# A change to a kernel

A Trainium2 kernel in raw Bass. Each change is traced through the code before it is run; then its result is given, and at the end why.

## The inputs

From the reference program:

~~~python
kernel_name = 'mk_gnn_preln_d4_gnn_r32_57c94d'
~~~

The reference program's inputs, by name, type and shape:

~~~text
x: float32 [3125, 64]
src: int32 [50000]
dst: int32 [50000]
edge_attr_16: float32 [50000, 16]
edge_attr_3: float32 [50000, 3]
edge_weight: float32 [50000]
L0_gnn_We: float32 [16, 64]
L0_gnn_be: float32 [64]
L0_gnn_W1: float32 [64, 64]
L0_gnn_b1: float32 [64]
L0_gnn_W2: float32 [64, 64]
L0_gnn_b2: float32 [64]
L2_gnn_W_node: float32 [3, 64, 64]
L2_gnn_W_e1: float32 [3, 3, 64]
L2_gnn_b_e1: float32 [3, 64]
L2_gnn_W_e2: float32 [3, 64, 64]
L2_gnn_b_e2: float32 [3, 64]
L2_gnn_Wa1: float32 [3, 131, 64]
L2_gnn_ba1: float32 [3, 64]
L2_gnn_Wa2: float32 [3, 64, 1]
L2_gnn_ba2: float32 [3, 1]
L2_gnn_bias: float32 [3, 64]
L2_gnn_ln_g: float32 [3, 64]
L2_gnn_ln_b: float32 [3, 64]
L3_gnn_W: float32 [64, 128]
L3_gnn_bn_gamma: float32 [64]
L3_gnn_bn_beta: float32 [64]
L3_gnn_bn_mean: float32 [64]
L3_gnn_bn_var: float32 [64]
~~~

## The kernel

This version passes the check below. Parts that the changes do not touch are left out, as marked.

~~~python
from contextlib import ExitStack
import concourse.bass as bass
from concourse import mybir
F32 = mybir.dt.float32
BF16 = mybir.dt.bfloat16
F16 = mybir.dt.float16
I16 = mybir.dt.int16
I32 = mybir.dt.int32
ALU = mybir.AluOpType
ACT = mybir.ActivationFunctionType
AX_X = mybir.AxisListType.X
N, E, D = 3125, 50000, 64
LO, HI = 125, 25
EP, EJ = 125, 400
DA, DB = 16, 3
T = 416
K = 4
U = 8
CH = 4
UC = U // CH
CT = K * UC
BODY = K * U
NB = T // BODY
assert NB * BODY == T and T >= E // 128 + HI
R = 4
STEPS, ALPHA = 10, 0.1
LAYERS = 3
LN_EPS = 1e-5
C = 24
C_ATT3, C_ONE, C_W, C_KEY, C_OTHER = DA, DA + DB, DA + DB + 1, DA + DB + 2, DA + DB + 3
C2, C2_KEY, C2_OTHER = 4, 0, 1
# ... lines 32 to 34 left out
ROUND = 12582912.0
# ... lines 36 to 47 left out
assert NR + NG * GB == HI
SEGS = (BINS, HI, HI)
SEG_AT = (0, BINS, BINS + HI)
BUCKETS = sum(SEGS)
# ... lines 52 to 57 stand in the diff
               We, be, W1, b1, W2, b2,
               W_node, W_e1, b_e1, W_e2, b_e2, Wa1, ba1, Wa2, ba2, bias2, ln_g, ln_b,
               W3, bn_gamma, bn_beta, bn_mean, bn_var, out):
    with ExitStack() as ctx:
        def sb(name, shape, dt=F32):
            return ctx.enter_context(nc.sbuf_tensor(name, shape, dt))
        def sem(name):
            return ctx.enter_context(nc.semaphore(name))
# ... lines 66 to 72 left out
        iota_row_b = sb("iota_row_b", [128, 128], BF16)
# ... lines 74 to 76 left out
        ident_b = sb("ident_b", [128, 128], BF16)
        before = sb("before", [128, 128])
        ones = sb("ones", [128, 128])
# ... lines 80 to 87 stand in the diff
        stage = sb("stage", [EP, 2, SG, C])
        stage_at = sb("stage_at", [EP, 2, SG], I32)
        xs = sb("xs", [LO, HI, D])
        hs = sb("hs", [LO, HI, D])
        hs2 = sb("hs2", [LO, HI, D])
        fs = sb("fs", [LO, HI, D])
        t1 = sb("t1", [LO, HI, D])
        t2 = sb("t2", [LO, HI, D])
# ... lines 96 to 99 left out
        deg = sb("deg", [LO, 2, HI])
# ... lines 101 to 108 left out
        wz = sb("wz", [K * C, K, D])
        wt = sb("wt", [K * C, K // 2, 2 * D])
        we2 = sb("we2", [128, 2 * D])
# ... lines 112 to 118 left out
        biasr = sb("biasr", [LO, D])
# ... lines 120 to 129 left out
        arena = sb("arena", [128, WORDS])
        used = [0]
        def carve(shape, dt=F32):
            n = 1
            for d in shape[1:]:
                n *= d
            w = -(-n // 2) if dt in (BF16, F16) else n
            assert used[0] + w <= WORDS, (used[0], w)
            a = arena[0:shape[0], used[0]:used[0] + w]
            used[0] += w
            if dt != F32:
                a = a.bitcast(dt)[:, 0:n]
            if len(shape) > 2:
                names = "abcd"[:len(shape) - 1]
                a = a.rearrange(f"p ({' '.join(names)}) -> p {' '.join(names)}",
                                **{x: d for x, d in zip(names, shape[1:])})
            return a
# ... lines 147 to 164 left out
        bin_of = carve([1, T3])
        turn_of = carve([1, T3])
# ... lines 167 to 191 left out
        pay = carve([128, CH, CT, C])
# ... lines 193 to 213 stand in the diff
        kept_last = carve([128, HI, LO])
# ... lines 215 to 220 left out
        hT = carve([D, PB, 128])
# ... lines 222 to 231 stand in the diff
        ohT_ps = ps[:, 6, 128:128 + K * 64].bitcast(BF16).rearrange("p (k e) -> p k e", k=K)
# ... lines 233 to 236 left out
        dve_step = sem("dve_step")
# ... lines 238 to 240 left out
        node_ready = sem("node_ready")
        table_in = sem("table_in")
        local_ready = sem("local_ready")
        pay_in = [sem(f"pay_in{c}") for c in range(CH)]
        at_ready = sem("at_ready")
        gathered = [sem(f"gathered{u}") for u in range(U)]
        slots_free = sem("slots_free")
        acc_done = sem("acc_done")
        acc_read = sem("acc_read")
        oh_ready = sem("oh_ready")
        tr_ready = sem("tr_ready")
        payT_ready = sem("payT_ready")
# ... lines 253 to 263 stand in the diff
        hid_ready = sem("hid_ready")
        zr_ready = sem("zr_ready")
        logit_ready = sem("logit_ready")
        att_ready = sem("att_ready")
# ... lines 268 to 305 left out
        turned = sem("turned")
# ... lines 307 to 342 left out
        def of(array, v):
            return array[:, v % R]
        block = ctx.enter_context(nc.Block())
        @block.sync
        def _(sp):
            sp.dma_start(key_i[:, 1, :], dst.rearrange("(p j) -> p j", p=EP)).then_inc(loaded0, 16)
            sp.dma_start(key_i[:, 0, :], src.rearrange("(p j) -> p j", p=EP)).then_inc(loaded0, 16)
            for to, frm in loads:
                sp.dma_start(to, frm).then_inc(loaded, 16)
# ... lines 352 to 355 left out
            for to, frm in block_loads:
                sp.dma_start(to, frm).then_inc(loaded, 16)
# ... lines 358 to 367 left out
            def write_table(to, frm, n):
                sp.wait_ge(node_ready, n + 1)
                sp.dma_start(to, frm).then_inc(table_in, 16)
            def stream(ep, frm, to):
                view = frm.rearrange("(p t) c -> p t c", p=128)
                with sp.Fori(0, NB) as i:
                    m = ep * NB + i
                    for c in range(CH):
                        sp.wait_ge(slots_free, m * U + (c + 1) * UC)
                        sp.dma_start(to[:, c, :, :], view[:, bass.ds(i * BODY + c * CT, CT), :]).then_inc(pay_in[c], 16)
# ... lines 378 to 385 left out
            sp.wait_ge(acc_done, 1)
# ... lines 387 to 396 left out
            with sp.Fori(0, LAYERS) as l:
                sp.wait_ge(layer_w_free, l + 1)
                for to, frm in layer_loads(l):
                    sp.dma_start(to, frm).then_inc(layer_w, 16)
# ... lines 401 to 406 left out
            sp.wait_ge(node_ready, EP_L3 + 2)
            sp.dma_start(out.rearrange("(p h) d -> p h d", p=LO), xs[:]).then_inc(out_done, 16)
            sp.wait_ge(out_done, 16)
        @block.gpsimd
        def _(pool):
# ... lines 412 to 451 left out
            def gather(ep, p, c_other, frm, width):
                hold(pool, table_in, 16 * (ep + 1))
                with pool.Fori(0, NB) as i:
                    m = ep * NB + i
                    for c in range(CH):
                        pool.wait_ge(pay_in[c], 16 * (m + 1))
# ... lines 458 to 460 left out
                        for u in range(c * U // CH, (c + 1) * U // CH):
                            for k in range(K):
                                j = (u * K + k) % CT
                                nc.gpsimd.indirect_dma_start(
                                    rows[:, u, k, 0:width], None, frm,
                                    bass.IndirectOffsetOnAxis(ap=at[:, c, j:j + 1], axis=0)).then_inc(gathered[u], 16)
# ... lines 467 to 479 left out
        def _(v):
            done = [0]
            def link(ins):
                done[0] += 1
                ins.then_inc(dve_step, 1)
                v.wait_ge(dve_step, done[0])
# ... lines 486 to 494 left out
            def over_hi(a):
                return a.unsqueeze(1).to_broadcast([LO, HI, D])
# ... lines 497 to 537 left out
            for s in range(3):
                with v.Fori(0, SEGS[s] // Q) as i:
                    lk = steps(v, 1, i)
# ... lines 541 to 590 left out
            nc.vector.tensor_scalar(hs[:], t1[:], 0.0, None, ALU.max).then_inc(node_ready, 1)
# ... lines 592 to 598 left out
            for r in range(2):
# ... lines 600 to 605 left out
                if r == 0:
                    sums = ps[0:1, 5:7, 0:T3 // 2]
                    two = "p (b t) -> p b t"
                    link(nc.vector.tensor_scalar(bin_of.rearrange(two, b=2), sums, -1.0, None, ALU.add))
                    link(nc.vector.tensor_scalar(turn_of, bin_of, 1.0 / EV, -(0.5 - 0.5 / EV), ALU.mult, ALU.add))
                    link(nc.vector.tensor_scalar(turn_of, turn_of, ROUND, None, ALU.add))
                    link(nc.vector.tensor_scalar(turn_of, turn_of, -ROUND, None, ALU.add))
                    link(nc.vector.scalar_tensor_tensor(turn_of, turn_of, -float(EV), bin_of, ALU.mult, ALU.add))
# ... lines 614 to 622 stand in the diff
            v.wait_ge(bin_loaded, 16)
# ... lines 624 to 626 left out
            for part in range(3):
                link(nc.vector.tensor_copy(wpart, w_rest))
                ins = nc.vector.tensor_copy(scal[:, :, 2 + part], wpart)
                if part < 2:
                    ins = nc.vector.tensor_tensor(w_rest, w_rest, wpart, ALU.subtract)
# ... lines 632 to 634 left out
            with v.Fori(0, T3 // BS) as i:
                nc.vector.tensor_copy(sc, scal[:, bass.ds(i * BS, BS), :]).then_inc(dve_step, 1)
                v.wait_ge(dve_step, i * 2 + (start + 1))
                for k in range(BS):
                    v.wait_ge(built, i * BS + (k + 1))
                    for part in range(3):
                        nc.vector.tensor_scalar(lhs[:, k, part, :], iota_row_b[:], sc[:, k, 0:1], sc[:, k, 2 + part:3 + part],
                                                ALU.is_equal, ALU.mult)
                    nc.vector.tensor_scalar(rhs[:, k, :], iota_col_h[:], sc[:, k, 1:2], None, ALU.is_equal).then_inc(op_ready, 1)
# ... lines 644 to 704 stand in the diff
            with v.Fori(0, NP) as i:
                v.wait_ge(proj_done, i + 2)
                y = ps[0:LO, 2, 0:PB * D].rearrange("p (k d) -> p k d", k=PB)
                nc.vector.tensor_tensor(t1[:, bass.ds(i * PB, PB), :], y, b2r[:].unsqueeze(1).to_broadcast([LO, PB, D]),
# ... lines 709 to 712 left out
            nc.vector.tensor_scalar(inv_deg[:], deg[:], 1e-30, None, ALU.max).then_inc(sqrt_in, 1)
# ... lines 714 to 726 left out
            def next_h(n, first, count, h, h_next):
                bl = bass.ds(first, count)
                sums = ps[0:LO, 7, 0:count * 2 * D].rearrange("p (k c) -> p k c", k=count)
                v.wait_ge(turned, n + 3)
                nc.vector.tensor_tensor(t2[:, bl, :], h[:, bl, :], sums[:, :, 0:D], ALU.add).then_inc(dve_step, 1)
                v.wait_ge(dve_step, n * 2 + (start + 1))
                nc.vector.tensor_tensor(t2[:, bl, :], t2[:, bl, :], sums[:, :, D:2 * D], ALU.add).then_inc(turned_read, 1)
# ... lines 734 to 737 left out
                nc.vector.tensor_tensor(h_next[:, bl, :], t1[:, bl, :], fs[:, bl, :], ALU.add).then_inc(h_ready, 1)
            with v.Fori(0, STEPS // 2) as s2:
                for half, (h, h_next) in enumerate(((hs, hs2), (hs2, hs))):
                    with v.Fori(0, CG - 1) as c:
                        next_h((s2 * 2 + half) * CG + c, c * CB, CB, h, h_next)
                    next_h((s2 * 2 + half) * CG + (CG - 1), (CG - 1) * CB, 1, h, h_next)
            done[0] += 2 * STEPS * CG
# ... lines 745 to 750 stand in the diff
            with v.Fori(0, LAYERS) as l:
                ln = [0]
                lstart = done[0]
                def lk(ins):
                    ln[0] += 1
                    ins.then_inc(dve_step, 1)
                    v.wait_ge(dve_step, l * COUNT + (lstart + ln[0]))
# ... lines 758 to 766 left out
                with v.Fori(0, NP) as i:
                    q = (l + 1) * NP + i
                    v.wait_ge(proj_done, q + 2)
                    y = flat[0:LO, 0:PB * 256].rearrange("p (k c) -> p k c", k=PB)
                    bl = bass.ds(i * PB, PB)
                    nc.vector.tensor_tensor(tab2[:, bl, 0:D], y[:, :, 0:D], be2r[:].unsqueeze(1).to_broadcast([LO, PB, D]), ALU.add)
                    nc.vector.tensor_copy(tab2[:, bl, D:2 * D], y[:, :, D:2 * D])
# ... lines 774 to 810 stand in the diff
                lk(nc.vector.tensor_tensor(t2[:], t2[:], over_hi(lnbr[:]), ALU.add))
                lk(nc.vector.tensor_scalar(t2[:], t2[:], floor[:, 0:1], None, ALU.max))
                lk(nc.vector.tensor_tensor(hs[:], hs[:], t2[:], ALU.add))
                v.sem_inc(layer_w_free, 1)
                for _ in range(COUNT - ln[0]):
                    lk(nc.vector.memset(rstd[:, 0:1], 0.0))
# ... lines 817 to 822 left out
            v.wait_ge(sqrt_out, 6 + LAYERS)
# ... lines 824 to 832 left out
            v.wait_ge(w_mm, 2 * LAYERS + 1)
            link(nc.vector.tensor_copy(w3T[:], ps[0:D, 7, 0:2 * D]))
            v.sem_inc(hs_ready, 1)
            with v.Fori(0, NP) as i:
                v.wait_ge(proj_done, i + (LAYERS + 1) * NP + 2)
                y = flat[0:LO, 0:PB * 256].rearrange("p (k c) -> p k c", k=PB)
                bl = bass.ds(i * PB, PB)
                nc.vector.tensor_tensor(t2[:, bl, :], y[:, :, 0:D], bnr[:, 1, :].unsqueeze(1).to_broadcast([LO, PB, D]), ALU.add)
# ... lines 841 to 868 stand in the diff
                a.wait_ge(sqrt_in, n + 1)
                nc.scalar.activation(to, frm, ACT.Sqrt).then_inc(sqrt_out, 1)
# ... lines 871 to 879 left out
            nc.scalar.copy(bin_rows[:, :, C3_W], wgt).then_inc(made_rows, 1)
# ... lines 881 to 888 left out
            nc.scalar.copy(dst_f[:], key[:, 1, :]).then_inc(made_rows, 1)
            root(rstd[:], var[:], 0)
            a.wait_ge(blk_ready, 1)
            with a.Fori(0, CG) as c:
                with a.Fori(0, HI // EV) as i:
                    m = c * (HI // EV) + i
                    for g in range(EV):
# ... lines 896 to 898 left out
                        nc.scalar.activation(ev[:, g, :], ps[:, g, 0:CW], ACT.Copy,
                                             accum_out=deg_bins[:, bass.ds(m * EV + g, 1)]).then_inc(ev_ready, 1)
                        a.wait_ge(ev_ready, m * EV + (g + 1))
                        nc.scalar.copy(ps[:, g, 0:CW], zeros[:]).then_inc(bank_free, 1)
                        a.dma_start(dense[bass.ds(c, 1), :, bass.ds(i * EV + g, 1), :].rearrange("o p b w -> (o p) (b w)"),
                                    ev[:, g, :]).then_inc(ev_out[g], 16)
            def payload(m, v_, bank):
# ... lines 906 to 925 stand in the diff
                    nc.scalar.copy(st[:], hs[:, bass.ds(i * PB, PB), :]).then_inc(st_ready, 1)
                    a.wait_ge(stT_done, q + 1)
                    a.wait_ge(proj_done, q + 1)
                    tp = flat[0:D, 4 * 512:4 * 512 + PB * 128].rearrange("p (k c) -> p k c", k=PB)
                    nc.scalar.copy(hT[:, :, 0:LO], tp[:, :, 0:LO]).then_inc(hT_ready, 1)
# ... lines 931 to 938 left out
            def take(n, to, frm):
                a.wait_ge(turned, n + 1)
                nc.scalar.copy(to, frm).then_inc(oT_ready, 1)
            with a.Fori(0, STEPS) as s:
# ... lines 943 to 945 left out
                        take(s * CG + i * 2 + p, oT[:, p, :], ps[:, p, 0:CW])
# ... lines 947 to 981 stand in the diff
            nc.scalar.activation(bnc[:, 1:2], bnc[:, 1:2], ACT.Sqrt)
            nc.scalar.activation(bnr[:, 3, :], bnr[:, 3, :], ACT.Sqrt).then_inc(sqrt_out, 1)
            a.wait_ge(hs_ready, 2 + LAYERS)
            project(1 + LAYERS, False)
            def turn3(i, u, before, more):
                m = i + EP_L3 * NB
                def prepare(v_):
                    a.wait_ge(slots_free, m * U + (v_ + U - R + 1))
                    a.wait_ge(ohT_done, (i + LAYERS * NB) * U + (v_ + 1))
                    nc.scalar.copy(of(ohT, v_), ohT_ps).then_inc(ohT_ready, 1)
                if before == 0:
# ... lines 993 to 1005 stand in the diff
                return nc.tensor.matmul(to, lhsT, rhs, start=start, stop=stop, skip_group_check=True)
            pe.sem_inc(proj_done, 1)
            pe.sem_inc(turned, 2)
# ... lines 1009 to 1011 left out
            mm(ps[0:EP, 7, BUCKETS:2 * BUCKETS], ones[0:EP, 0:EP], cnt).then_inc(prefixed, 1)
# ... lines 1013 to 1026 left out
            def load4(at_, lowest, highest):
                _, values = nc.values_load_multi_w_load_instructions(at_, engines=(pe.engine,), min_val=lowest, max_val=highest)
                return values
            with pe.Fori(0, T3 // BS) as i:
                for k in range(BS):
                    if k % 4 == 0:
                        banks = load4(bank_of[0:1, bass.ds(i * BS + k, 4)], 0, (EV - 1) * 512)
                        needs = load4(need[0:1, bass.ds(i * BS + k, 4)], 1, BINS)
                    pe.wait_ge(op_ready, i * BS + (k + 1))
                    hold(pe, bank_free, needs[k % 4])
                    for part in range(3):
# ... lines 1038 to 1074 stand in the diff
                if more:
                    turn_payload(i, u + 1, 6 + (u + 1) % 2)
                pe.wait_ge(payT_ready, i * U + (u + 1))
                if before == 2:
# ... lines 1079 to 1093 stand in the diff
                hold(pe, st_ready, q + 1)
                for k in range(PB):
                    ins = nc.tensor.transpose(flat[0:D, 4 * 512 + k * 128:4 * 512 + k * 128 + LO], st[:, k, :], ident[0:LO, 0:LO])
# ... lines 1097 to 1099 left out
            with pe.Fori(0, NP) as i:
                turn_blocks(0, i)
                mm(ps[0:D, 0, :].rearrange("p (k c) -> p k c", c=128)[:, :, 0:LO], w1s[:], hT[:, 0:4, 0:LO])
                mm(ps[0:D, 1, 0:LO], w1s[:], hT[:, 4, 0:LO]).then_inc(mlp_done, 1)
# ... lines 1104 to 1111 left out
            def turn(n, frm, count):
# ... lines 1113 to 1116 left out
                ins.then_inc(turned, 1)
# ... lines 1118 to 1145 left out
            def project(ph, w, width):
                with pe.Fori(0, NP) as i:
                    turn_blocks(ph, i)
                    for k in range(PB):
                        ins = mm(flat[0:LO, k * 256:k * 256 + width], hT[:, k, 0:LO], w[:, 0:width])
                    ins.then_inc(proj_done, 1)
# ... lines 1152 to 1165 stand in the diff
                nc.tensor.transpose(ps[0:D, 7, 0:D], wn[:], ident[0:D, 0:D]).then_inc(w_mm, 1)
                hold(pe, w_prep, l + 1)
                mm(ps[0:D, 7, 128:128 + 2 * D], wnT[:], wa1[:].rearrange("p s d -> p (s d)")).then_inc(w_mm, 1)
                hold(pe, hs_ready, l + 2)
                project(l + 1, wcat, 3 * D)
# ... lines 1171 to 1177 stand in the diff
                    def hidden(v_):
                        pe.wait_ge(payT_ready, m * U + (v_ + 1))
                        for q in range(K // 2):
# ... lines 1181 to 1186 stand in the diff
                    pe.wait_ge(ohT_ready, n1 + 1)
# ... lines 1188 to 1205 stand in the diff
                ins = nc.tensor.transpose(ps[0:D, 7, h * D:(h + 1) * D], w3d[:, h, :], ident[0:D, 0:D])
            ins.then_inc(w_mm, 1)
            pe.wait_ge(hs_ready, LAYERS + 2)
            project(LAYERS + 1, w3T, 2 * D)
# ... lines 1210 to 1231 stand in the diff
        'L2_gnn_W_node', 'L2_gnn_W_e1', 'L2_gnn_b_e1', 'L2_gnn_W_e2', 'L2_gnn_b_e2', 'L2_gnn_Wa1', 'L2_gnn_ba1',
# ... lines 1233 to 1253 left out
~~~

## The check

Each version is built for the chip and then run in the instruction-level simulator with its race detector on. The run must end, and the outputs must be finite and agree with the reference within bounds. A version can fail by a data race, a semaphore race, a deadlock, NaN or inf, wrong values, a read of memory that it has not written, or a refusal by the build. The simulator fills memory that was never written with NaN and refuses most reads of bytes that still belong to an earlier tile.

## Change 1, to the kernel above

~~~diff
--- before.py
+++ after.py
@@ -52,6 +52,9 @@
 SEG_T = (T3, T, T)
 Q = 5
 EP_L0, EP_L2, EP_L3 = 0, 1, 1 + LAYERS
+AB, AP, MW = 7, 68, 96
+assert (AB - 1) * AP + MW <= 512 and 4 * AB >= HI and AP > D
+ACC_LAST = (HI - 1) // AB * 512 + (HI - 1) % AB * AP
 PB = 5
 NP = HI // PB
 def gnn_kernel(nc, x, src, dst, edge_attr_16, edge_attr_3, edge_weight,
@@ -80,8 +83,8 @@
         ones_b = sb("ones_b", [128, EJ], BF16)
         zeros = sb("zeros", [128, CW])
         zeros_b = sb("zeros_b", [128, 512], BF16)
-        blk = sb("blk", [1, 2, T], I32)
-        blk_id = sb("blk_id", [1, T], I32)
+        acc_at = sb("acc_at", [1, 2, T], I32)
+        tab_at = sb("tab_at", [1, 2, T], I32)
         lo_src = sb("lo_src", [EP, EJ])
         dst_f = sb("dst_f", [EP, EJ])
         pos_src = sb("pos_src", [EP, EJ], I32)
@@ -193,21 +196,18 @@
         pay2 = carve([128, CH, CT, C2])
         at = carve([128, CH, CT], I32)
         rows = carve([128, U, K, 2 * D])
-        oh = carve([128, R, K, 128], BF16)
+        oh = carve([128, R, K, 128])
+        ohb = carve([128, R, K, 128], BF16)
         ohT = carve([128, R, K, 128], BF16)
-        wb = carve([128, CH, 3, CT], BF16)
-        w_left = carve([128, CH, CT])
         payT = carve([K * C, R, 128])
         hid = carve([128, R, K // 2, 128])
         s1 = carve([128, R, 2, K, D])
         zr = carve([128, R, K, D])
         logit = carve([128, R, K])
         att = carve([128, R, K])
-        msg = carve([128, R, K, D])
-        left = carve([128, R, K, D])
-        mb = carve([128, R, 3, K, D], BF16)
+        msg = carve([128, R, K, MW])
         tab2 = carve([LO, HI, 2 * D])
-        local_b = carve([LO, 3, HI, D], BF16)
+        local_b = carve([LO, HI, 3, D], BF16)
         assert used[0] <= (CG - 1) * NR * CW + HI * LO
         used[0] = 0
         kept = carve([128, CG - 1, NR, CW])
@@ -222,10 +222,18 @@
         uT = carve([D, PB, 128])
         ps = ctx.enter_context(nc.psum_tensor("ps", [128, 8, 512], F32))
         flat = ps[:].rearrange("p b c -> p (b c)")
-        acc = flat[:, 0:HI * D]
-        acc3 = acc[0:LO, :].rearrange("p (h d) -> p h d", d=D)
+        FB = HI // AB
+        acc_full = ps[0:LO, 0:FB, 0:AB * AP].rearrange("p g (b c) -> p g b c", b=AB)
+        acc_rest = ps[0:LO, FB, 0:(HI - FB * AB) * AP].rearrange("p (b c) -> p b c", c=AP)
+        def in_full(a):
+            return a[:, 0:FB * AB].rearrange("p (g b) d -> p g b d", g=FB)
+        def in_rest(a):
+            return a[:, FB * AB:HI]
         def lin(u):
-            return ps[:, 4 + u % 2, :].rearrange("p (s k d) -> p s k d", s=2, k=K)
+            return ps[:, 4 + u % 2, 0:K * D].rearrange("p (k d) -> p k d", k=K)
+        LT = 3 * D
+        local_ps = ps[:, 4:6, 0:2 * LT].rearrange("p q (k s d) -> p q k s d", k=2, s=3)
+        edge_ps = ps[:, 4:6, 2 * LT:2 * LT + 2 * D].rearrange("p q (k d) -> p q k d", k=2)
         def payT_ps(bank):
             return ps[0:K * C, bank, 0:128]
         hid_ps = ps[:, 7, 0:256].rearrange("p (q e) -> p q e", q=K // 2)
@@ -253,11 +261,8 @@
         lin_ready = sem("lin_ready")
         sum_ready = sem("sum_ready")
         msg_ready = sem("msg_ready")
-        w_step = sem("w_step")
-        m0_ready = sem("m0_ready")
-        left_ready = sem("left_ready")
-        m1_ready = sem("m1_ready")
-        m2_ready = sem("m2_ready")
+        add_a = sem("add_a")
+        add_b = sem("add_b")
         ohT_done = sem("ohT_done")
         ohT_ready = sem("ohT_ready")
         hid_done = sem("hid_done")
@@ -614,9 +619,14 @@
                     link(nc.vector.tensor_scalar(bank_of, turn_of, 512.0, None, ALU.mult))
                     link(nc.vector.tensor_scalar(need, bin_of, 1.0, None, ALU.add))
                 else:
-                    link(nc.vector.tensor_scalar(blk[:, 1, :], ps[0:1, 5, 0:T], float(D), -float(D), ALU.mult, ALU.add))
-                    link(nc.vector.tensor_scalar(blk_id[:], ps[0:1, 5, 0:T], 3.0, float(HI * D - 3), ALU.mult, ALU.add))
-                    link(nc.vector.tensor_scalar(blk[:, 0, :], ps[0:1, 6, 0:T], float(D), -float(D), ALU.mult, ALU.add))
+                    for side, bank in ((1, 5), (0, 6)):
+                        block_of, bank_no = bin_of[:, 0:T], turn_of[:, 0:T]
+                        link(nc.vector.tensor_scalar(block_of, ps[0:1, bank, 0:T], -1.0, None, ALU.add))
+                        link(nc.vector.tensor_scalar(tab_at[:, side, :], block_of, float(3 * D), None, ALU.mult))
+                        link(nc.vector.tensor_scalar(bank_no, block_of, 1.0 / AB, -(0.5 - 0.5 / AB), ALU.mult, ALU.add))
+                        link(nc.vector.tensor_scalar(bank_no, bank_no, ROUND, None, ALU.add))
+                        link(nc.vector.tensor_scalar(bank_no, bank_no, -ROUND, float(512 - AB * AP), ALU.add, ALU.mult))
+                        link(nc.vector.scalar_tensor_tensor(acc_at[:, side, :], block_of, float(AP), bank_no, ALU.mult, ALU.add))
             link(nc.vector.tensor_scalar(bin_end[:, 0:BINS - 1], tsum[0:1, 1:BINS], float(BS), None, ALU.add))
             link(nc.vector.memset(bin_end[:, BINS - 1:BINS], T3 + BS))
             v.sem_inc(blk_ready, 1)
@@ -644,61 +654,52 @@
                 v.sem_inc(dve_step, 1)
                 v.wait_ge(op_ready, (i + 1) * BS)
             done[0] += 2 * (T3 // BS)
-            def one_hots(m, v_, p, c_key, split_weights=False):
+            def one_hots(m, v_, p, c_key, weights, turned):
                 c = v_ % U // UC
                 if v_ % UC == 0:
                     v.wait_ge(pay_in[c], 16 * (m + (v_ // U + 1)))
-                    if split_weights:
-                        w, x = p[:, c, :, C_W], (m * CH + v_ // UC) * 3
-                        nc.vector.tensor_copy(wb[:, c, 0, :], w).then_inc(w_step, 1)
-                        v.wait_ge(w_step, x + 1)
-                        nc.vector.tensor_tensor(w_left[:, c, :], w, wb[:, c, 0, :], ALU.subtract).then_inc(w_step, 1)
-                        v.wait_ge(w_step, x + 2)
-                        nc.vector.tensor_copy(wb[:, c, 1, :], w_left[:, c, :]).then_inc(w_step, 1)
-                        v.wait_ge(w_step, x + 3)
-                        nc.vector.tensor_tensor(wb[:, c, 2, :], w_left[:, c, :], wb[:, c, 1, :], ALU.subtract)
                 v.wait_ge(slots_free, m * U + (v_ + U - R + 1))
+                j0 = v_ * K % CT
+                if weights:
+                    nc.vector.tensor_copy(of(msg, v_)[:, :, D], p[:, c, j0:j0 + K, C_W])
                 for k in range(K):
-                    j = (v_ * K + k) % CT
-                    ins = nc.vector.tensor_scalar(of(oh, v_)[:, k, :], iota_row_b[:], p[:, c, j, c_key:c_key + 1], None, ALU.is_equal)
+                    key_at = p[:, c, j0 + k, c_key:c_key + 1]
+                    if turned:
+                        nc.vector.tensor_scalar(of(ohb, v_)[:, k, :], iota_row_b[:], key_at, None, ALU.is_equal)
+                    ins = nc.vector.tensor_scalar(of(oh, v_)[:, k, :], iota_row_b[:], key_at, None, ALU.is_equal)
                 ins.then_inc(oh_ready, 1)
-            def add_rows(m, v_, halves):
+            def by_two(a):
+                return a.rearrange("p (q k) d -> p q k d", q=2)
+            def add_local_rows(m, v_, n1, edge):
                 v.wait_ge(lin_ready, m * U + (v_ + 1))
                 v.wait_ge(gathered[v_ % U], 16 * K * (m + 1))
-                if halves == 2:
-                    nc.vector.tensor_tensor(of(s1, v_), lin(v_), rows[:, v_ % U].rearrange("p k (s d) -> p s k d", s=2),
-                                            ALU.add).then_inc(sum_ready, 1)
-                else:
-                    nc.vector.tensor_tensor(of(s1, v_)[:, 0], lin(v_)[:, 0], rows[:, v_ % U, :, 0:D], ALU.add).then_inc(sum_ready, 1)
-            def take_first(m, v_, relu):
-                v.wait_ge(m0_ready, m * U + (v_ + 1))
-                if relu:
-                    nc.vector.scalar_tensor_tensor(of(left, v_), of(s1, v_)[:, 0], 0.0, of(mb, v_)[:, 0], ALU.max,
-                                                   ALU.subtract).then_inc(left_ready, 1)
-                else:
-                    nc.vector.tensor_tensor(of(left, v_), of(msg, v_), of(mb, v_)[:, 0], ALU.subtract).then_inc(left_ready, 1)
-            def third_part(m, v_):
-                v.wait_ge(m1_ready, m * U + (v_ + 1))
-                nc.vector.tensor_tensor(of(mb, v_)[:, 2], of(left, v_), of(mb, v_)[:, 1], ALU.subtract).then_inc(m2_ready, 1)
+                to, at_ = (1, D) if edge else (0, 0)
+                sums = by_two(of(s1, v_)[:, to])
+                nc.vector.tensor_tensor(sums, local_ps[:, :, :, 0], by_two(rows[:, v_ % U, :, at_:at_ + D]), ALU.add).then_inc(add_a, 1)
+                if edge:
+                    nc.vector.tensor_tensor(by_two(of(s1, v_)[:, 0]), edge_ps, by_two(rows[:, v_ % U, :, 0:D]), ALU.add)
+                v.wait_ge(add_a, n1 + 1)
+                nc.vector.tensor_tensor(sums, sums, local_ps[:, :, :, 1], ALU.add).then_inc(add_b, 1)
+                v.wait_ge(add_b, n1 + 1)
+                nc.vector.tensor_tensor(sums, sums, local_ps[:, :, :, 2], ALU.add).then_inc(sum_ready, 1)
+            v.wait_ge(pay_in[0], 16)
+            link(nc.vector.memset(msg, 0.0))
             def turn0(i, u, before, more):
                 if before == 0:
-                    one_hots(i, u, pay, C_KEY, True)
+                    one_hots(i, u, pay, C_KEY, True, False)
                 if more:
-                    one_hots(i, u + 1, pay, C_KEY, True)
-                if before:
-                    take_first(i, u - 1, True)
-                add_rows(i, u, 1)
-                if before:
-                    third_part(i, u - 1)
+                    one_hots(i, u + 1, pay, C_KEY, True, False)
+                v.wait_ge(lin_ready, i * U + (u + 1))
+                v.wait_ge(gathered[u], 16 * K * (i + 1))
+                nc.vector.tensor_tensor(of(s1, u)[:, 0], lin(u), rows[:, u, :, 0:D], ALU.add).then_inc(sum_ready, 1)
             over_units(v, turn0)
-            take_first(NB - 1, U - 1, True)
-            third_part(NB - 1, U - 1)
             v.wait_ge(acc_done, 1)
             v.wait_ge(bank_free, EV + BINS)
             nc.vector.tensor_reduce(deg[:, 0, :], deg_bins[0:LO, :].rearrange("p (c h) -> p h c", c=CG), AX_X, ALU.add)
-            nc.vector.tensor_reduce(deg[:, 1, :], flat[0:LO, HI * D:HI * D + 3 * HI].rearrange("p (h s) -> p h s", s=3),
-                                    AX_X, ALU.add)
-            nc.vector.tensor_tensor(hs[:], hs[:], acc3, ALU.add).then_inc(acc_read, 1)
+            nc.vector.tensor_copy(deg[:, 1, 0:FB * AB].rearrange("p (g b) -> p g b", g=FB), acc_full[:, :, :, D])
+            nc.vector.tensor_copy(deg[:, 1, FB * AB:HI], acc_rest[:, :, D])
+            nc.vector.tensor_tensor(in_full(hs), in_full(hs), acc_full[:, :, :, 0:D], ALU.add)
+            nc.vector.tensor_tensor(in_rest(hs), in_rest(hs), acc_rest[:, :, 0:D], ALU.add).then_inc(acc_read, 1)
             v.wait_ge(acc_read, 1)
             v.sem_inc(hs_ready, 1)
             link(nc.vector.tensor_scalar(deg[:], deg[:], 1.0, None, ALU.add))
@@ -745,6 +746,7 @@
             v.wait_ge(h_ready, CG * (STEPS + 1))
             link(nc.vector.tensor_tensor(t1[:], t2[:], over_d(last_in[:]), ALU.mult))
             link(nc.vector.tensor_tensor(xs[:], xs[:], t1[:], ALU.add))
+            link(nc.vector.memset(msg, 0.0))
             layer_norm(link, xs[:], t1[:], t2[:], 3)
             link(nc.vector.tensor_scalar(hs[:], t1[:], 0.0, None, ALU.max))
             COUNT = 16 + LN_LINKS
@@ -774,37 +776,38 @@
                     nc.vector.tensor_copy(t1[:, bl, :], y[:, :, 2 * D:3 * D]).then_inc(proj_read, 1)
                 v.wait_ge(proj_read, (l + 2) * NP + 1)
                 v.sem_inc(node_ready, 1)
-                lk(nc.vector.tensor_copy(local_b[:, 0], t1[:]))
-                lk(nc.vector.tensor_tensor(t1[:], t1[:], local_b[:, 0], ALU.subtract))
-                lk(nc.vector.tensor_copy(local_b[:, 1], t1[:]))
-                lk(nc.vector.tensor_tensor(t1[:], t1[:], local_b[:, 1], ALU.subtract))
-                lk(nc.vector.tensor_copy(local_b[:, 2], t1[:]))
+                lk(nc.vector.tensor_copy(local_b[:, :, 0], t1[:]))
+                lk(nc.vector.tensor_tensor(t1[:], t1[:], local_b[:, :, 0], ALU.subtract))
+                lk(nc.vector.tensor_copy(local_b[:, :, 1], t1[:]))
+                lk(nc.vector.tensor_tensor(t1[:], t1[:], local_b[:, :, 1], ALU.subtract))
+                lk(nc.vector.tensor_copy(local_b[:, :, 2], t1[:]))
                 v.sem_inc(local_ready, 1)
+                def message(m, v_, n1):
+                    v.wait_ge(att_ready, n1 + 1)
+                    nc.vector.tensor_tensor(of(msg, v_)[:, :, 0:D], of(s1, v_)[:, 0], of(att, v_).unsqueeze(2).to_broadcast([128, K, D]),
+                                            ALU.mult).then_inc(msg_ready, 1)
                 def turn2(i, u, before, more):
                     m = (l + EP_L2) * NB + i
-                    n = (l * NB + i) * U + u
+                    n1 = (l * NB + i) * U + u
                     if before == 0:
-                        one_hots(m, u, pay, C_KEY)
+                        one_hots(m, u, pay, C_KEY, False, True)
                     if more:
-                        one_hots(m, u + 1, pay, C_KEY)
-                    add_rows(m, u, 2)
+                        one_hots(m, u + 1, pay, C_KEY, False, True)
+                    add_local_rows(m, u, n1, True)
                     v.wait_ge(sum_ready, m * U + (u + 1))
                     nc.vector.scalar_tensor_tensor(of(zr, u), of(s1, u)[:, 1], 0.0, wa2r[:].unsqueeze(1).to_broadcast([128, K, D]),
                                                    ALU.max, ALU.mult).then_inc(zr_ready, 1)
                     if before:
-                        take_first(m, u - 1, False)
-                    v.wait_ge(zr_ready, n + 1)
+                        message(m, u - 1, (l * NB + i) * U + (u - 1))
+                    v.wait_ge(zr_ready, n1 + 1)
                     nc.vector.tensor_reduce(of(logit, u), of(zr, u), AX_X, ALU.add).then_inc(logit_ready, 1)
-                    if before:
-                        third_part(m, u - 1)
-                    v.wait_ge(att_ready, n + 1)
-                    nc.vector.tensor_tensor(of(msg, u), of(s1, u)[:, 0], of(att, u).unsqueeze(2).to_broadcast([128, K, D]),
-                                            ALU.mult).then_inc(msg_ready, 1)
                 over_units(v, turn2)
-                take_first((l + EP_L2) * NB + (NB - 1), U - 1, False)
-                third_part((l + EP_L2) * NB + (NB - 1), U - 1)
+                message((l + EP_L2) * NB + (NB - 1), U - 1, l * (NB * U) + (NB * U - 1))
                 v.wait_ge(acc_done, l + EP_L2 + 1)
-                nc.vector.tensor_tensor(t1[:], acc3, over_hi(biasr[:]), ALU.add).then_inc(acc_read, 1)
+                nc.vector.tensor_tensor(in_full(t1), acc_full[:, :, :, 0:D],
+                                        biasr[:].unsqueeze(1).unsqueeze(1).to_broadcast([LO, FB, AB, D]), ALU.add)
+                nc.vector.tensor_tensor(in_rest(t1), acc_rest[:, :, 0:D],
+                                        biasr[:].unsqueeze(1).to_broadcast([LO, HI - FB * AB, D]), ALU.add).then_inc(acc_read, 1)
                 v.wait_ge(acc_read, l + EP_L2 + 1)
                 layer_norm(lk, t1[:], t2[:], t1[:], l + 4)
                 lk(nc.vector.tensor_tensor(t2[:], t2[:], over_hi(lngr[:]), ALU.mult))
@@ -841,28 +844,23 @@
                 nc.vector.tensor_copy(t1[:, bl, :], y[:, :, D:2 * D]).then_inc(proj_read, 1)
             v.wait_ge(proj_read, (LAYERS + 2) * NP + 1)
             v.sem_inc(node_ready, 1)
-            link(nc.vector.tensor_copy(local_b[:, 0], t2[:]))
-            link(nc.vector.tensor_tensor(t2[:], t2[:], local_b[:, 0], ALU.subtract))
-            link(nc.vector.tensor_copy(local_b[:, 1], t2[:]))
-            link(nc.vector.tensor_tensor(t2[:], t2[:], local_b[:, 1], ALU.subtract))
-            link(nc.vector.tensor_copy(local_b[:, 2], t2[:]))
+            link(nc.vector.tensor_copy(local_b[:, :, 0], t2[:]))
+            link(nc.vector.tensor_tensor(t2[:], t2[:], local_b[:, :, 0], ALU.subtract))
+            link(nc.vector.tensor_copy(local_b[:, :, 1], t2[:]))
+            link(nc.vector.tensor_tensor(t2[:], t2[:], local_b[:, :, 1], ALU.subtract))
+            link(nc.vector.tensor_copy(local_b[:, :, 2], t2[:]))
             v.sem_inc(local_ready, 1)
             def turn3(i, u, before, more):
                 m = i + EP_L3 * NB
                 if before == 0:
-                    one_hots(m, u, pay2, C2_KEY)
+                    one_hots(m, u, pay2, C2_KEY, False, True)
                 if more:
-                    one_hots(m, u + 1, pay2, C2_KEY)
-                if before:
-                    take_first(m, u - 1, False)
-                add_rows(m, u, 1)
-                if before:
-                    third_part(m, u - 1)
+                    one_hots(m, u + 1, pay2, C2_KEY, False, True)
+                add_local_rows(m, u, (i + LAYERS * NB) * U + u, False)
             over_units(v, turn3)
-            take_first(EP_L3 * NB + NB - 1, U - 1, False)
-            third_part(EP_L3 * NB + NB - 1, U - 1)
             v.wait_ge(acc_done, EP_L3 + 1)
-            nc.vector.tensor_tensor(xs[:], xs[:], acc3, ALU.add).then_inc(node_ready, 1)
+            nc.vector.tensor_tensor(in_full(xs), in_full(xs), acc_full[:, :, :, 0:D], ALU.add)
+            nc.vector.tensor_tensor(in_rest(xs), in_rest(xs), acc_rest[:, :, 0:D], ALU.add).then_inc(node_ready, 1)
         @block.scalar
         def _(a):
             def root(to, frm, n):
@@ -906,20 +904,14 @@
                 a.wait_ge(slots_free, m * U + (v_ + U - R + 1))
                 a.wait_ge(tr_ready, m * U + (v_ + 1))
                 nc.scalar.copy(of(payT, v_), payT_ps(bank)).then_inc(payT_ready, 1)
-            def second_part(m, v_):
-                a.wait_ge(left_ready, m * U + (v_ + 1))
-                nc.scalar.copy(of(mb, v_)[:, 1], of(left, v_)).then_inc(m1_ready, 1)
             def turn0(i, u, before, more):
                 if before == 0:
                     payload(i, u, 6 + u % 2)
                 if more:
                     payload(i, u + 1, 6 + (u + 1) % 2)
-                if before:
-                    second_part(i, u - 1)
                 a.wait_ge(sum_ready, i * U + (u + 1))
-                nc.scalar.activation(of(mb, u)[:, 0], of(s1, u)[:, 0], ACT.Relu).then_inc(m0_ready, 1)
+                nc.scalar.activation(of(msg, u)[:, :, 0:D], of(s1, u)[:, 0], ACT.Relu).then_inc(msg_ready, 1)
             over_units(a, turn0)
-            second_part(NB - 1, U - 1)
             def project(ph, mlp):
                 with a.Fori(0, NP) as i:
                     q = i + ph * NP
@@ -947,35 +939,26 @@
                 a.wait_ge(group_done, s + 1)
                 take(s * CG + (CG - 1), oT_last, ps[:, 2, 0:LO])
             root(rstd[:], var[:], 3)
-            def first_part(n1, v_):
-                a.wait_ge(msg_ready, n1 + 1)
-                nc.scalar.copy(of(mb, v_)[:, 0], of(msg, v_)).then_inc(m0_ready, 1)
             with a.Fori(0, LAYERS) as l:
                 a.wait_ge(hs_ready, l + 2)
                 project(l + 1, False)
                 def turn2(i, u, before, more):
                     m = (l + EP_L2) * NB + i
-                    def prepare(v_, turn_before):
+                    def prepare(v_):
                         payload(m, v_, 6)
-                        if turn_before:
-                            second_part(m, u - 1)
                         n1 = (l * NB + i) * U + v_
                         a.wait_ge(hid_done, n1 + 1)
                         nc.scalar.activation(of(hid, v_), hid_ps, ACT.Relu).then_inc(hid_ready, 1)
                         a.wait_ge(ohT_done, n1 + 1)
                         nc.scalar.copy(of(ohT, v_), ohT_ps).then_inc(ohT_ready, 1)
                     if before == 0:
-                        prepare(u, False)
+                        prepare(u)
                     if more:
-                        prepare(u + 1, before > 0)
-                    else:
-                        second_part(m, u - 1)
+                        prepare(u + 1)
                     n1 = (l * NB + i) * U + u
                     a.wait_ge(logit_ready, n1 + 1)
                     nc.scalar.activation(of(att, u), of(logit, u), ACT.Sigmoid, bias=ba2c[:, 0:1]).then_inc(att_ready, 1)
-                    first_part(n1, u)
                 over_units(a, turn2)
-                second_part((l + EP_L2) * NB + (NB - 1), U - 1)
                 root(rstd[:], var[:], l + 4)
             root(rstd[:], var[:], 4 + LAYERS)
             a.wait_ge(sqrt_in, 6 + LAYERS)
@@ -993,13 +976,9 @@
                     prepare(u)
                 if more:
                     prepare(u + 1)
-                if before:
-                    second_part(m, u - 1)
                 a.wait_ge(sum_ready, m * U + (u + 1))
-                nc.scalar.activation(of(msg, u), of(s1, u)[:, 0], ACT.Silu).then_inc(msg_ready, 1)
-                first_part((i + LAYERS * NB) * U + u, u)
+                nc.scalar.activation(of(msg, u)[:, :, 0:D], of(s1, u)[:, 0], ACT.Silu).then_inc(msg_ready, 1)
             over_units(a, turn3)
-            second_part(EP_L3 * NB + NB - 1, U - 1)
         @block.tensor
         def _(pe):
             def mm(to, lhsT, rhs, start=True, stop=True):
@@ -1038,37 +1017,30 @@
                         ins = mm(flat[:, bass.ds(banks[k % 4], CW)], lhs[:, k, part, :], rhs[:, k, :], start=False, stop=False)
                     ins.then_inc(built, 1)
             pe.wait_ge(bank_free, EV + BINS)
-            def clear(ep, extra=0):
+            def clear(ep):
                 if not (isinstance(ep, int) and ep == 0):
                     pe.wait_ge(acc_read, ep)
-                for b in range(4):
-                    w = min(512, HI * D + extra - b * 512)
-                    ins = mm(ps[:, b, 0:w], zeros_b[:, 0:128], zeros_b[:, 0:w], stop=False)
+                for b in range(FB + 1):
+                    ins = mm(ps[:, b, :], zeros_b[:, 0:128], zeros_b[:], stop=False)
                 return ins
             def finish_pass():
-                mm(ps[:, 3, 0:HI * D - 3 * 512], zeros_b[:, 0:128], zeros_b[:, 0:HI * D - 3 * 512],
-                   start=False).then_inc(acc_done, 1)
-            known = {}
-            def blocks_of(key_of, i, v_):
-                if v_ not in known or known[v_][0] is not i:
-                    known[v_] = (i, load4(blk[0:1, key_of, bass.ds(i * BODY + v_ * K, K)], 0, (HI - 1) * D))
-                return known[v_][1]
+                mm(ps[:, FB, :], zeros_b[:, 0:128], zeros_b[:], start=False).then_inc(acc_done, 1)
+            def load_unit(table_, side, i, v_, highest):
+                return load4(table_[0:1, side, bass.ds(i * BODY + v_ * K, K)], 0, highest)
             def turn_payload(m, v_, bank):
                 c = v_ % U // UC
                 if v_ % UC == 0:
                     pe.wait_ge(pay_in[c], 16 * (m + (v_ // U + 1)))
                 j = v_ * K % CT
                 nc.tensor.transpose(payT_ps(bank), pay[:, c, j:j + K, :].rearrange("p k c -> p (k c)"), ident[:]).then_inc(tr_ready, 1)
-            def sum_up(m, v_, offs, degrees=None):
-                pe.wait_ge(m2_ready, m * U + (v_ + 1))
+            def sum_up(i, m, v_, side):
+                offs = load_unit(acc_at, side, i, v_, ACC_LAST)
+                pe.wait_ge(oh_ready, m * U + (v_ + 1))
+                pe.wait_ge(msg_ready, m * U + (v_ + 1))
                 for k in range(K):
-                    if degrees:
-                        mm(flat[:, bass.ds(degrees[k], 3)], of(oh, v_)[:, k, :], wb[:, v_ % U // UC, :, v_ * K % CT + k],
-                           start=False, stop=False)
-                    for part in range(3):
-                        ins = mm(acc[:, bass.ds(offs[k], D)], of(oh, v_)[:, k, :], of(mb, v_)[:, part, k, :], start=False, stop=False)
+                    ins = mm(flat[:, bass.ds(offs[k], MW)], of(oh, v_)[:, k, :], of(msg, v_)[:, k, :], start=False, stop=False)
                 ins.then_inc(slots_free, 1)
-            clear(0, 3 * HI).then_inc(slots_free, U)
+            clear(0).then_inc(slots_free, U)
             def turn0(i, u, before, more):
                 if before == 0:
                     turn_payload(i, u, 6 + u % 2)
@@ -1079,15 +1051,10 @@
                     pe.wait_ge(sum_ready, i * U + (u - 1))
                 mm(ps[:, 4 + u % 2, 0:K * D], of(payT, u), wl0[:].rearrange("p k d -> p (k d)")).then_inc(lin_ready, 1)
                 if before == 2:
-                    sum_up0(i, u - 2)
-            def sum_up0(i, v_):
-                degrees = load4(blk_id[0:1, bass.ds(i * BODY + v_ * K, K)], HI * D, HI * D + 3 * (HI - 1))
-                pe.wait_ge(oh_ready, i * U + (v_ + 1))
-                sum_up(i, v_, blocks_of(1, i, v_), degrees)
+                    sum_up(i, i, u - 2, 1)
             over_units(pe, turn0)
-            known.clear()
-            sum_up0(NB - 1, U - 2)
-            sum_up0(NB - 1, U - 1)
+            for v_ in (U - 2, U - 1):
+                sum_up(NB - 1, NB - 1, v_, 1)
             finish_pass()
             def turn_blocks(ph, i):
                 q = i + ph * NP
@@ -1152,14 +1119,13 @@
             def turn_one_hots(m, v_):
                 pe.wait_ge(oh_ready, m * U + (v_ + 1))
                 for k in range(K):
-                    ins = nc.tensor.transpose(ohT_ps[:, k, :], of(oh, v_)[:, k, :], ident_b[:])
+                    ins = nc.tensor.transpose(ohT_ps[:, k, :], of(ohb, v_)[:, k, :], ident_b[:])
                 ins.then_inc(ohT_done, 1)
-            def add_local(v_, half, offs, start):
+            def add_local(v_, offs):
+                table_rows = local_b.rearrange("p h s d -> p (h s d)")
                 for k in range(K):
-                    for part in range(3):
-                        table_part = local_b[:, part].rearrange("p h d -> p (h d)")
-                        ins = mm(lin(v_)[:, half, k, :], ohT[0:LO, v_ % R, k, :], table_part[:, bass.ds(offs[k], D)],
-                                 start=start and part == 0, stop=part == 2)
+                    ins = mm(ps[:, 4 + k // 2, k % 2 * LT:(k % 2 + 1) * LT], ohT[0:LO, v_ % R, k, :],
+                             table_rows[:, bass.ds(offs[k], LT)], start=k % 2 == 0)
                 return ins
             with pe.Fori(0, LAYERS) as l:
                 hold(pe, layer_w, 16 * LW * (l + 1))
@@ -1171,7 +1137,6 @@
                 hold(pe, proj_read, (l + 2) * NP + 1)
                 clear(l + EP_L2)
                 hold(pe, local_ready, l + 1)
-                known.clear()
                 def turn2(i, u, before, more):
                     m = (l + EP_L2) * NB + i
                     n1 = (l * NB + i) * U + u
@@ -1181,6 +1146,7 @@
                             ins = mm(hid_ps[:, q, :], wt[:, q, :], of(payT, v_))
                         ins.then_inc(hid_done, 1)
                         turn_one_hots(m, v_)
+                    offs = load_unit(tab_at, 1, i, u, (HI - 1) * LT)
                     if before == 0:
                         turn_payload(m, u, 6)
                         hidden(u)
@@ -1188,18 +1154,19 @@
                     if more:
                         turn_payload(m, u + 1, 6)
                     pe.wait_ge(hid_ready, n1 + 1)
-                    pe.wait_ge(sum_ready, m * U + (u - 1))
+                    pe.wait_ge(sum_ready, m * U + u)
+                    add_local(u, offs)
                     for q in range(K // 2):
-                        mm(ps[:, 4 + u % 2, q * 128:(q + 1) * 128], of(hid, u)[:, q, :], we2[:])
-                    mm(ps[:, 4 + u % 2, K * D:2 * K * D], of(payT, u), wz[:].rearrange("p k d -> p (k d)"), stop=False)
-                    add_local(u, 1, blocks_of(1, i, u), False).then_inc(lin_ready, 1)
+                        mm(edge_ps[:, q].rearrange("p k d -> p (k d)"), of(hid, u)[:, q, :], we2[:], start=False)
+                        ins = mm(local_ps[:, q, :, 0, :], of(payT, u), wz[:, 2 * q:2 * q + 2, :], start=False)
+                    ins.then_inc(lin_ready, 1)
                     if more:
                         hidden(u + 1)
                     if before == 2:
-                        sum_up(m, u - 2, blocks_of(1, i, u - 2))
+                        sum_up(i, m, u - 2, 1)
                 over_units(pe, turn2)
                 for v_ in (U - 2, U - 1):
-                    sum_up((l + EP_L2) * NB + (NB - 1), v_, blocks_of(1, NB - 1, v_))
+                    sum_up(NB - 1, (l + EP_L2) * NB + (NB - 1), v_, 1)
                 finish_pass()
             pe.wait_ge(w_prep, LAYERS + 1)
             for h in range(2):
@@ -1210,22 +1177,21 @@
             pe.wait_ge(proj_read, (LAYERS + 2) * NP + 1)
             clear(EP_L3)
             pe.wait_ge(local_ready, LAYERS + 1)
-            known.clear()
             def turn3(i, u, before, more):
                 m = i + EP_L3 * NB
+                offs = load_unit(tab_at, 0, i, u, (HI - 1) * LT)
                 if before == 0:
                     turn_one_hots(m, u)
                 pe.wait_ge(ohT_ready, (i + LAYERS * NB) * U + (u + 1))
-                if before == 2:
-                    pe.wait_ge(sum_ready, m * U + (u - 1))
-                add_local(u, 0, blocks_of(0, i, u), True).then_inc(lin_ready, 1)
+                pe.wait_ge(sum_ready, m * U + u)
+                add_local(u, offs).then_inc(lin_ready, 1)
                 if more:
                     turn_one_hots(m, u + 1)
                 if before == 2:
-                    sum_up(m, u - 2, blocks_of(0, i, u - 2))
+                    sum_up(i, m, u - 2, 0)
             over_units(pe, turn3)
             for v_ in (U - 2, U - 1):
-                sum_up(EP_L3 * NB + NB - 1, v_, blocks_of(0, NB - 1, v_))
+                sum_up(NB - 1, EP_L3 * NB + NB - 1, v_, 0)
             finish_pass()
 _INS = ['x', 'src', 'dst', 'edge_attr_16', 'edge_attr_3', 'edge_weight',
         'L0_gnn_We', 'L0_gnn_be', 'L0_gnn_W1', 'L0_gnn_b1', 'L0_gnn_W2', 'L0_gnn_b2',
~~~

### Trace

1. Hunks in diff order.
 - Constants: `AB, AP, MW = 7, 68, 96`, `ACC_LAST`.
 - SBUF: `blk`/`blk_id` become `acc_at`/`tab_at`. Arena: `oh` becomes fp32, `ohb` is new, `wb`, `w_left`, `left`, `mb` go, `msg` widens to 96, `local_b` is reordered.
 - PSUM views: `acc_full`/`acc_rest` (banks 0-3), `lin`, `local_ps`, `edge_ps` (banks 4-5).
 - Semaphores: five go; `add_a`, `add_b` are added.
 - Vector: tables, `one_hots`, `add_local_rows`, two memsets of `msg`, `message`, accumulator reads, `local_b` writes.
 - Scalar: Relu/Silu write `msg` directly; second and first parts go.
 - TensorE: `clear`, `finish_pass`, `load_unit`, `sum_up`, `add_local`, turns 0, 2, 3.

2. Accumulator geometry. Block 6 starts at 6*68 = 408 and ends at 408+96 = 504, inside a bank. Block 24 starts at 3*512+3*68 = 1740 = `ACC_LAST` and ends at 1836 < 2048. A 96-wide product overlaps the next block's first 28 columns. Does this corrupt sums? Those are `msg` columns 68..95, zeroed by `memset(msg, 0.0)` and never written after: message writes use 0:D, the weight copy uses column D. They add zero.

3. Tables. For b=0, b/7-3/7 rounds to 0; b=6 gives 3/7, to 0; b=7 gives 4/7, to 1; b=24 gives 3. Offset is 68b + 36*bank: b=7 gives 512, b=24 gives 1740. `tab_at` is 192b, top 4608 = `(HI-1)*LT`, ending at 4800 = HI*3*D. The reuse of `bin_of` and `turn_of` in r=1 follows linked Vector reads in r=0; every step is linked, and `blk_ready` follows. Left-out lines could read `bin_of` later; none printed does.

4. Arena words. `oh` +1024, `ohb` +1024, `wb` and `w_left` -80, `left` -1024, `mb` -1536, `msg` +512: net -80. `local_b` is unchanged, so the printed assert and budget hold.

5. First memset. Could `msg` still hold adjacency operands? `clear(0).then_inc(slots_free, U)` runs after TensorE waits `bank_free, EV + BINS`, and the payload DMA waits `slots_free`; the memset waits `pay_in[0]` at 16. The old `oh` and `wb` writes had this gate. The DMA-side waits on `ev_out` are left out. Scalar first writes `msg` after `sum_ready`, which Vector raises after the linked memset.
 The second memset follows `h_ready` for the last step, which needs the last `kept` products; `hT` is carved beyond `kept_last`, past the edge buffers.

6. `one_hots`. Unit 0 waits `slots_free` 5 of the initial 8; unit 4 waits 9, meaning unit 0's `sum_up` finished. So `msg`, `oh` and `ohb` slots are free. `j0 = v_*K % CT` with CT=8 gives 0, 4, and K fits. The weight copy precedes the instruction that raises `oh_ready` on the FIFO Vector queue, and `sum_up` waits for both `oh_ready` and `msg_ready`. The product is fp32 by fp32; the transpose uses bf16 `ohb` with `ident_b` into a bf16 view.

7. Written bits in banks 4 and 5. k=0 has start=True: by the Trainium skill's PSUM page the bank's bits clear, columns 0:192 are written. k=1 has start False on clear bits: overwrites 192:384. k=2, 3 do the same in bank 5. `edge_ps` at 384:512 has clear bits, so `we2` overwrites. `wz` lands on part 0 at columns 0:64 and 192:256, where bits are set, and accumulates. Shapes match: output [128,2,64], moving [96,2,64]. Nothing stale enters.

8. Row sums. Old half 1 was `wz` plus local plus rows D:2D; new `to=1, at_=D` is equal. Old half 0 was `we2` plus rows 0:D; the edge add is equal. The three adds are linked by `add_a` and `add_b` at n1+1; both count only layer and final-pass units, as n1 does: pass 3 starts at LAYERS*NB*U. Each add has one PSUM input, and partition plus three free dimensions.

9. Reuse of banks 4 and 5 each unit. Does TensorE overwrite before Vector finishes? It waits `sum_ready, m*U + u`, raised by the last add of unit u-1, behind the edge add in FIFO order. Turn 0 still alternates banks and keeps the u-1 count. No concurrent bank access remains.

10. Cycle test, layer turn u=5. TensorE needs `sum_ready` of 4, writes lin 5, then `hidden(6)`, needing `payT_ready` 6 and `oh_ready` 6. Vector's `one_hots` 6 needs the slot of 2, freed by `sum_up(2)` in TensorE turn 4, needing `message` 2 from Vector turn 3. Scalar reaches prepare 6 after att 4, needing logit 4 from Vector turn 4. `sum_up(3)` needs `message` 3, issued in Vector turn 4. No cycle. Turn 3 has Scalar raise `msg_ready` after `sum_ready`; `sum_up(3)` in turn 5 is met. At the end `message` U-1 is issued after the loop, for n1 = l*NB*U+NB*U-1, which serves the trailing `sum_up`.

11. `msg_ready` counts: pass 0 raises NB*U, each layer NB*U, matching m*U+v_+1. The incrementing engine changes between passes only past `acc_done`, so no wait has two possible suppliers. `att` and `s1` slots are reread before their four-unit reuse.

12. Accumulator reads. `clear` writes all 512 columns of banks 0-3 with start=True, after `acc_read`; `finish_pass` adds zeros to bank 3 and raises `acc_done`, and matmuls complete in order. `deg[:, 1]` takes column D for 21+4 blocks; hs, t1 and xs use the same 21+4 split. The deg reads precede the instruction that raises `acc_read`. `biasr` broadcasts over two zero-step dimensions, which is a legal operand form.

13. Link counts: the two memsets use `link` outside the layer loop and before `lstart` is taken, so dve_step totals stay exact. `lk` calls per layer are unchanged in number.

14. No fault found. The riskiest new access is the strided `wz` accumulation beside overwritten regions, closed by `start=k % 2 == 0` per bank; next is single-buffered banks 4-5, closed by `pe.wait_ge(sum_ready, m * U + u)`. Remaining doubt is in left-out lines that gate the arena. The forecast is a pass.

Verdict before the run: it passes the check (chance of passing: 83 in 100).

### Result

The version passed the check.

## Why change 1 passed

A near version failed with a data race:

~~~text
RaceCondition: Single-core race (core 0)
WRITE(arena) without proper synchronization with prior op READ(arena) which is Pool instruction #602, but this WRITE is only synchronized with Pool instructions through #513.
Prior Instruction I-606 :  PL TensorCopy out=[dt.float32@stage_set:[[384, 125], [1, 192]]] in=[dt.float32@arena_set:R[Pool_tmp_617][[35400, 125], [1, 192]]] 
Current Instruction I-2155 : DVE Memset out=[dt.float32@arena_set+13760:[[35400, 128], [1, 1536]]] mode=Const constant=0  update:S[dve_step]++1
~~~

From that version to this one (the hunks that bear on the fault; 4 others are left out):

~~~diff
--- before.py
+++ after.py
@@ -683,4 +683,5 @@
                 v.wait_ge(add_b, n1 + 1)
                 nc.vector.tensor_tensor(sums, sums, local_ps[:, :, :, 2], ALU.add).then_inc(sum_ready, 1)
+            v.wait_ge(pay_in[0], 16)
             link(nc.vector.memset(msg, 0.0))
             def turn0(i, u, before, more):
~~~

The easiest place to break is the new `link(nc.vector.memset(msg, 0.0))` before the edge passes. `msg` is carved from `arena`, which earlier stages use under other names. In the near version the memset had no wait on `pay_in[0]` in front. Its message pairs DVE Memset I-2155, writing 1536 elements per partition from `arena_set+13760` (R·K·MW = 4·4·96 = 1536, so `msg`), with Pool TensorCopy I-606, which copies 192 elements out of `arena` into `stage`. The memset was ordered only through Pool instruction #513, and the read is #602.

The differing line is `v.wait_ge(pay_in[0], 16)`. The SP queue raises `pay_in[0]` when the first payload chunk has landed. That load likely follows the Pool copies through `stage` and the stored payload; those waits are left out, but the race report is gone once the line is present.

Formerly Vector's first writes to these edge buffers stood in `one_hots`, behind `v.wait_ge(pay_in[c], 16 * (m + (v_ // U + 1)))`, which is 16 for unit 0. The hoisted memset runs before that wait, so it needs its own. The deciding rule is the message's: a write must be synchronized with the prior read of the same memory.

The trace in hindsight. The forecast was right. Step 5 decided it: it names the first memset and quotes the gate, `pay_in[0]` at 16. It asks about "adjacency operands" and `ev_out`, while the near run shows a Pool read into `stage` as the prior access, so the reason is partial; step 14 then ranks other places as riskiest. Step 12's "after `acc_read`" does not hold for `clear(0)`, which skips that wait and follows `pe.wait_ge(bank_free, EV + BINS)`. The recounts hold: 1740, 4608, 4800, net -80 words, `slots_free` 5 and 9. Step 5 rests on left-out lines for what precedes the payload load and for where `hT` is carved; step 3 does so for later readers of `bin_of`. The pass settles these arena doubts for the simulator; a chip was not run.

To carry over. When an initializing write is hoisted ahead of the first use of a buffer carved from a shared arena, check that it still stands behind a wait covering every engine and DMA that read or wrote those bytes under an earlier name.
